# A change to a kernel

A Trainium2 kernel in raw Bass. Each change is traced through the code before it is run; then its result is given, and at the end why.

## The inputs

From the reference program:

~~~python
kernel_name = 'mk_conv_preact_d1_conv_nchw512_015b0d'
_drawn_inputs = setup_inputs
def setup_inputs(seed: int = 0):
    np.random.seed(seed)
    _w = jnp.asarray
    def _rec_inputs():
        import jax
        import jax.numpy as jnp
        _gk = jax.random.key(seed)
        x = -0.0001732 + 1 * jax.random.normal(jax.random.fold_in(_gk, 1), (4, 512, 48, 48), jnp.float32)
        return x
    x = _rec_inputs()
    def _L0_conv_setup():
        import jax, jax.numpy as jnp
        import numpy as np
        HEADS = 8
        key = jax.random.key(seed)
        ks = jax.random.split(key, 6)
        b, c, w, h = (4, 512, 48, 48)
        qc, vc = (512, 512)
        s = 1.0 / np.sqrt(c)
        return {'x': jax.random.normal(ks[0], (b, c, w, h), dtype=jnp.float32), 'Wq': jax.random.normal(ks[1], (qc, c), dtype=jnp.float32) * s, 'Wk': jax.random.normal(ks[2], (qc, c), dtype=jnp.float32) * s, 'Wv': jax.random.normal(ks[3], (vc, c), dtype=jnp.float32) * s, 'Wsc': jax.random.normal(ks[4], (vc, c), dtype=jnp.float32) * s, 'gamma': jax.random.normal(ks[5], (1, vc, 1, 1), dtype=jnp.float32)}
    _L0_conv_all = _L0_conv_setup()
    _L0_conv_in = {k: v for k, v in _L0_conv_all.items() if k in ('Wq', 'Wk', 'Wv', 'Wsc', 'gamma', )}
    del _L0_conv_all
    return {
        "x": x,
        "L0_conv_Wq": _L0_conv_in["Wq"],
        "L0_conv_Wk": _L0_conv_in["Wk"],
        "L0_conv_Wv": _L0_conv_in["Wv"],
        "L0_conv_Wsc": _L0_conv_in["Wsc"],
        "L0_conv_gamma": _L0_conv_in["gamma"],
    }
def setup_inputs(seed=0):
    import zlib
    import numpy as np
    out = dict(_drawn_inputs(seed))
    spreads = {}
    factors = {}
    for name, (base, spread) in spreads.items():
        noise = np.random.default_rng([zlib.crc32(name.encode()), seed]).standard_normal(out[name].shape)
        drawn = base * np.exp(spread * noise) if base else spread * noise
        out[name] = jnp.asarray(drawn.astype(out[name].dtype))
    for name, factor in factors.items():
        out[name] = (out[name] * factor).astype(out[name].dtype)
    return out
~~~

## The kernel

This version passes the check below. Parts that the changes do not touch are left out, as marked.

~~~python
from contextlib import ExitStack
import concourse.bass as bass
from concourse import mybir
F32 = mybir.dt.float32
F16 = mybir.dt.float16
BF16 = mybir.dt.bfloat16
ALU = mybir.AluOpType
ACT = mybir.ActivationFunctionType
AX = mybir.AxisListType
P = 128
BATCH, C, N = 4, 512, 48 * 48
HEADS = 8
D = C // HEADS
CT = C // P
PAIRS = HEADS // 2
CH = 384
NCH = N // CH
QT = CH // P
MT = N // P
KT = N // CH
V1 = 2 * D + 1
AW = D + 1
OW = AW + 1
PB = 4
GROUP = C // 32
EPS = 1e-5
WS = 64.0
QS = 8.0
ONE = 256.0
SS = QS * QS
BLOCKS = BATCH * PAIRS
CHUNKS = BLOCKS * NCH
DS = MT // 2
STEPS = CHUNKS * MT
TOPS = CHUNKS * MT
LEAD = MT + 4
KH, DH, DL, QH, QL = range(5)
AHEAD = (("k", 0), ("k", 1), ("k", 2), ("k", 3), ("k", 4), ("k", 5), ("q", 0), ("v", 0), ("v", 1),
         ("v", 2), ("v", 3), ("v", 4), ("v", 5), ("q", 1), ("q", 2), ("q", 3), ("q", 4), ("q", 5))
FIRST = tuple(("k", c) for c in range(NCH)) + (("q", 0),)
BESIDE = (("q", 1), ("v", 0), ("v", 1), ("v", 2), ("v", 3), ("v", 4), ("v", 5), ("q", 2), ("q", 3),
          ("q", 4), ("q", 5))
def slot_unit(n, m):
    if m == DS - 1:
        return None
    if m < 2:
        return ("sc", n)
    g, c = divmod(n, NCH)
    if g + 1 == BLOCKS:
        return None
    kind, part = AHEAD[3 * c + m // 2 - 1]
    return (kind, g + 1, part)
def root_unit(n, m):
    g, c = divmod(n, NCH)
    if m == DS - 1 and g % PAIRS == 1 and g // PAIRS + 1 < BATCH and c in (1, 2):
        return ("r", g // PAIRS + 1, c - 1)
    return None
def units():
    out = [("r", 0, 0), ("r", 0, 1)]
    out += [(kind, 0, c) for kind, c in FIRST + BESIDE]
    out.append(("c", 0))
    for n in range(CHUNKS):
        for m in range(DS):
            if m == 0 and n >= 2:
                out.append(("f", n - 2))
            if m % 2 == 1 and slot_unit(n, m):
                out.append(slot_unit(n, m))
            if m == DS - 1 and n + 1 < CHUNKS:
                out.append(("c", n + 1))
            if root_unit(n, m):
                out.append(root_unit(n, m))
    out += [("f", CHUNKS - 2), ("f", CHUNKS - 1)]
    return out
UNITS = units()
PLACE = {u: i for i, u in enumerate(UNITS)}
BY_ACT = ("k", "c")
LEFT = {}
for _u in UNITS:
    LEFT[_u] = 1 + sum(1 for x in LEFT if (x[0] in BY_ACT) == (_u[0] in BY_ACT))
UPPER = {u: i + 1 for i, u in enumerate(u for u in UNITS if u[0] in "qv")}
KCOUNT = {u: i + 1 for i, u in enumerate(u for u in UNITS if u[0] == "k")}
OPENING = 2 + len(FIRST) + len(BESIDE) + 1
def build(nc, x, wq, wk, wv, wsc, gamma, out):
    ctx = ExitStack()
    with ctx:
        def sb(name, shape, dt):
            return ctx.enter_context(nc.sbuf_tensor(name, shape, dt))
        def sem(name):
            return ctx.enter_context(nc.semaphore(name))
        QK = sb("QK", [P, 2, 5, N], F16)
        V = sb("V", [P, 2, MT, 2 * V1], F16)
        X = sb("X", [P, 2, 2, CT, N], F16)
        WT = sb("WT", [P, 4, 2, CT, C], F16)
        PE32 = sb("PE32", [P, PB, 2 * CH], F32)
        PLO = sb("PLO", [P, PB, 2 * CH], F16)
        KF = sb("KF", [P, (MT + 2) * P], F32)
        DF = sb("DF", [P, CH], F32)
# ... lines 98 to 101 left out
        MXC = sb("MXC", [P, CH], F32)
        CR = sb("CR", [P, CH], F16)
        ones = sb("ones", [P, P], F16)
        c16 = sb("c16", [P, QT, P], F16)
        identf = sb("identf", [P, P], F32)
        identh = sb("identh", [P, P], F16)
        gmat = sb("gmat", [P, P], F32)
# ... lines 109 to 111 left out
        stat = sb("stat", [P, CT, NCH * 6], F32)
        mv = sb("mv", [P, CT, 2], F32)
        gam = sb("gam", [P, PAIRS], F32)
        gn = sb("gn", [P, 11, CT], F32)
        gn_mean, gn_dev, gn_sq, gn_var, gn_ve, gn_root, gn_r, gn_a, gn_b, gn_rstd, gn_bias = (
            gn[:, i, :] for i in range(11))
        SL = [ctx.enter_context(nc.psum_tensor(f"SL{i}", [P, 2, 512], F32)) for i in range(2)]
        MX = ctx.enter_context(nc.psum_tensor("MX", [P, 2, 512], F32))
        OB = ctx.enter_context(nc.psum_tensor("OB", [P, 512], F32))
        PJ = ctx.enter_context(nc.psum_tensor("PJ", [P, 512], F32))
        SLB = [SL[i][:, h, :] for i in range(2) for h in range(2)]
        wnat = QK[:, :, :, :].rearrange("p a i n -> p (a i n)").bitcast(F32)[:, 0:4 * CT * C].rearrange(
            "p (w t c) -> p w t c", w=4, t=CT)
        first = X[:, 1, :, :, :].rearrange("p a t n -> p (a t n)").bitcast(F32).rearrange(
            "p (c t n) -> p c t n", c=NCH, t=CT)
        def bank(u):
            i = PLACE[u]
            if i < 2 or i >= OPENING - 1:
                return PJ
            return (PJ, *SLB)[(i - 2) % 5]
        def same_bank_before(u):
            i = PLACE[u]
            if i == 0:
                return None
            if i < 2 or i >= OPENING:
                return UNITS[i - 1]
            if i == OPENING - 1:
                return UNITS[max(k for k in range(i) if bank(UNITS[k]) is PJ)]
            if i - 2 == 0:
                return UNITS[1]
            return UNITS[i - 5] if i - 5 >= 2 else None
        s_const = sem("s_const")
        s_wld = [sem(f"s_wld{i}") for i in range(4)]
        s_gam = sem("s_gam")
        s_cc0 = sem("s_cc0")
        s_w = sem("s_w")
        s_wh = sem("s_wh")
        s_wf = sem("s_wf")
        s_x0 = [sem(f"s_x0{i}") for i in range(NCH)]
        s_pj = sem("s_pj")
        s_pja = sem("s_pja")
        s_pjd = sem("s_pjd")
        s_upper = sem("s_upper")
# ... lines 155 to 172 left out
        s_ld = [sem(f"s_ld{i}") for i in range(3)]
        s_st = [sem(f"s_st{i}") for i in range(3)]
        s_gx = sem("s_gx")
        s_gst = sem("s_gst")
        s_gt = sem("s_gt")
        s_gh = sem("s_gh")
        s_gl = sem("s_gl")
        s_gno = sem("s_gno")
        s_gv = sem("s_gv")
        s_gn = sem("s_gn")
        s_gn0 = sem("s_gn0")
        s_gs = sem("s_gs")
        s_rstd = sem("s_rstd")
        block = ctx.enter_context(nc.Block())
        def rows_of(n):
            g, c = divmod(n, NCH)
            b, j = divmod(g, PAIRS)
            return slice(b * C + j * P, b * C + (j + 1) * P), slice(c * CH, (c + 1) * CH)
        def stats_part(n, m):
            g, c = divmod(n, NCH)
            if g % PAIRS or g // PAIRS + 1 == BATCH or not 3 <= m < 3 + CT:
                return None
            return (g // PAIRS, c, m - 3)
        def norm_part(n, m, late):
            g, c = divmod(n, NCH)
            if g % PAIRS != 2 or g // PAIRS + 1 == BATCH or not 0 <= m - late < CT:
                return None
            return (g // PAIRS, c, m - late)
        @block.sync
        def _(sp):
            def load_piece(b, p):
                rows = x[b * C:(b + 1) * C, :].rearrange("(t p) n -> p t n", p=P)
                sp.dma_start(gx[:, :, :], rows[:, :, p * CH:(p + 1) * CH]).then_inc(s_gx, 16)
            def load_x(n):
                rows, cols = rows_of(n)
                if n >= 3:
                    sp.wait_ge(s_st[n % 3], 16 * (n // 3))
                sp.dma_start(xr[:, n % 3, :], x[rows, cols]).then_inc(s_ld[n % 3], 16)
            def store(n):
                rows, cols = rows_of(n)
                sp.wait_ge(s_fo, n + 1)
                sp.dma_start(out[rows, cols], xr[:, n % 3, :]).then_inc(s_st[n % 3], 16)
            rows = x[0:C, :].rearrange("(t p) n -> p t n", p=P)
            for c in range(NCH):
                sp.dma_start(first[:, c, :, :], rows[:, :, c * CH:(c + 1) * CH]).then_inc(s_x0[c], 16)
                if c in (1, 3, 4, 5):
                    w = (1, 3, 4, 5).index(c)
                    src = (wk, wq, wv, wsc)[w].rearrange("(t p) c -> p t c", p=P)
                    sp.dma_start(wnat[:, w, :, :], src).then_inc(s_wld[w], 16)
            for j in range(PAIRS):
                sp.dma_start(gam[:, j:j + 1], gamma[j * P:(j + 1) * P].rearrange("(p o) -> p o", o=1)
                             ).then_inc(s_gam, 16)
            load_x(0)
            for n in range(CHUNKS):
                g, c = divmod(n, NCH)
                b, j = divmod(g, PAIRS)
                if j == 0 and b + 1 < BATCH:
                    if c:
                        sp.wait_ge(s_gst, NCH * (b + 1) + c)
                    elif b:
                        sp.wait_ge(s_gno, NCH * b)
                    load_piece(b + 1, c)
                if j == 2 and b + 1 < BATCH:
                    if c:
                        sp.wait_ge(s_gno, NCH * b + c)
                    else:
                        sp.wait_ge(s_gst, NCH * (b + 2))
                    load_piece(b + 1, c)
                if n >= 2:
# ... lines 242 to 246 left out
            for s in range(3):
                sp.wait_ge(s_st[s], 16 * (CHUNKS // 3))
        @block.tensor
        def _(pe):
            PARTS3 = [(0, 0), (0, 1), (1, 0)]
            WEIGHT = {"k": 0, "q": 1, "sc": 3}
            def left(u):
                if u[0] in BY_ACT:
                    pe.wait_ge(s_pja, LEFT[u])
                else:
                    pe.wait_ge(s_pjd, LEFT[u])
            def project(u, lo=0, hi=2):
                kind, dst = u[0], bank(u)
                if kind == "sc":
                    g, c = divmod(u[1], NCH)
                else:
                    g, c = u[1], u[2]
                b, j = divmod(g, PAIRS)
                if lo == 0:
                    if same_bank_before(u):
                        left(same_bank_before(u))
                    if b == 0 and PLACE[u] < OPENING:
                        pe.wait_ge(s_gl, NCH if kind == "v" else c + 1)
                    if b and j == 0 and kind == "k":
                        pe.wait_ge(s_gno, NCH * b)
                terms = [(wp, p, t) for t in range(CT) for wp, p in PARTS3]
                if kind == "v":
                    work = [(i, *x) for i in range(QT) for x in terms]
                else:
                    work = [(0, *x) for x in terms]
                half = len(work) // 2
                for i, wp, p, t in work[lo * half:hi * half]:
                    edge = dict(start=(wp, p, t) == terms[0], stop=(wp, p, t) == terms[-1])
                    if kind == "v":
                        m = c * QT + i
                        last = pe.matmul(dst[:, i * P:(i + 1) * P], X[:, b % 2, p, t, m * P:(m + 1) * P],
                                         WT[:, 2, wp, t, j * P:(j + 1) * P], **edge)
                    else:
                        last = pe.matmul(dst[:, 0:CH], WT[:, WEIGHT[kind], wp, t, j * P:(j + 1) * P],
                                         X[:, b % 2, p, t, c * CH:(c + 1) * CH], **edge)
                if hi == 2:
                    last.then_inc(s_pj, 1)
            def root(u):
                left(same_bank_before(u)) if same_bank_before(u) else None
                pe.wait_ge(s_gv, 3 * u[1] + 1 + u[2])
                pe.matmul(PJ[:, 0:CT], gmat[:, :], gn_var if u[2] else mv[:, :, 0], start=True,
                          stop=True).then_inc(s_pj, 1)
            def shift_rows(n):
                u = ("c", n)
                left(same_bank_before(u))
                pe.wait_ge(s_cc, 3 * n + 3)
                for i in range(QT):
                    last = pe.matmul(PJ[:, i * P:(i + 1) * P], c16[:, i, :], identh[:, :], start=True, stop=True)
                last.then_inc(s_pj, 1)
            def turn(n):
                u = ("f", n)
                left(same_bank_before(u))
                pe.wait_ge(s_wt, n + 1)
                for i in range(QT):
                    last = pe.transpose(PJ[:, i * P:(i + 1) * P], attn[:, n % 2, i * P:(i + 1) * P], identf[:, :])
                last.then_inc(s_pj, 1)
            def top(U):
                n, k = divmod(U, MT)
                g, c = divmod(n, NCH)
                i, t = divmod(k, KT)
                if k == 0:
                    left(("q", g, c))
                    left(("k", g, NCH - 1))
                if U:
                    pe.wait_ge(s_mxf, U)
                if U % 2:
                    pe.wait_ge(s_mxc, U // 2 + 1)
                for h in range(2):
                    r = slice(h * D, (h + 1) * D)
                    last = pe.matmul(MX[:, h, 0:CH], QK[r, g % 2, QH, c * CH + i * P:c * CH + (i + 1) * P],
                                     QK[r, g % 2, KH, t * CH:(t + 1) * CH], start=True, stop=True)
                last.then_inc(s_mx, 1)
            def score(n, k):
                g, c = divmod(n, NCH)
                s = n * MT + k
                if s >= 2:
                    pe.wait_ge(s_exp, s - 1)
                else:
                    for u in UNITS[OPENING - 6:OPENING - 1]:
                        left(u)
                if k == 0:
                    pe.wait_ge(s_pja, LEFT["c", n])
                    pe.wait_ge(s_dk, KCOUNT["k", g, NCH - 1])
                q = slice(c * CH, (c + 1) * CH)
                keys = slice(k * P, (k + 1) * P)
# ... lines 337 to 341 left out
                for a, b in ((DH, QH), (DL, QH), (DH, QL)):
                    for h in range(2):
                        r = slice(h * D, (h + 1) * D)
                        last = pe.matmul(SL[k % 2][:, h, 0:CH], QK[r, g % 2, a, keys], QK[r, g % 2, b, q],
                                         start=False, stop=a == DH and b == QL, skip_group_check=True)
                last.then_inc(s_score, 1)
            def weigh(s):
                n, k = divmod(s, MT)
# ... lines 350 to 355 left out
                for h in range(2):
                    for i in range(QT):
# ... lines 358 to 362 left out
                                  skip_group_check=True)
                        pe.matmul(acc[:, 0:D], upper, v[:, 0:D], start=False, stop=False, skip_group_check=True)
                        last = pe.matmul(acc, PLO[:, s % PB, p0:p0 + P], v[:, D:V1], start=False,
                                         stop=k == MT - 1 and h == 1 and i == QT - 1, skip_group_check=True)
                last.then_inc(s_av, 1)
            pe.wait_ge(s_const, 3)
            for w in range(4):
                pe.wait_ge(s_wld[w], 16)
                for t in range(CT):
                    n = w * CT + t
                    if n >= 4:
                        pe.wait_ge(s_wf, n - 3)
                    for o in range(CT):
                        last = pe.transpose(SLB[n % 4][:, o * P:(o + 1) * P], wnat[:, w, o, t * P:(t + 1) * P],
                                            identf[:, :])
                    last.then_inc(s_w, 1)
            root(("r", 0, 0))
            root(("r", 0, 1))
            pe.wait_ge(s_wf, 16)
            for kind, c in FIRST:
                project((kind, 0, c))
            for i, (kind, c) in enumerate(BESIDE):
                project((kind, 0, c))
                top(2 * i)
                top(2 * i + 1)
            pe.wait_ge(s_const, 8)
            shift_rows(0)
            for n in range(CHUNKS):
                for m in range(DS):
                    s = n * MT + 2 * m
                    U = s + LEAD
                    if U < TOPS:
                        top(U)
# ... lines 396 to 416 left out
        def _(act):
            def keys_diff_upper(u):
                g, c = u[1], u[2]
                act.wait_ge(s_df, KCOUNT[u])
                act.activation(QK[:, g % 2, DH, c * CH:(c + 1) * CH], DF[:, :], ACT.Copy).then_inc(s_dh, 1)
            def leave(u):
                kind = u[0]
                if kind not in "kqv":
                    return
                g, c = u[1], u[2]
                src = bank(u)[:, 0:CH]
                act.wait_ge(s_pj, PLACE[u] + 1)
                if kind == "k":
                    act.activation(KF[:, 2 * P + c * CH:2 * P + (c + 1) * CH], src, ACT.Copy,
                                   scale=QS / WS).then_inc(s_kf, 1)
                    act.activation(QK[:, g % 2, KH, c * CH:(c + 1) * CH], src, ACT.Copy,
                                   scale=QS / WS).then_inc(s_pja, 1)
                if kind == "q":
                    act.activation(QK[:, g % 2, QH, c * CH:(c + 1) * CH], src, ACT.Copy,
                                   scale=QS / WS).then_inc(s_upper, 1)
                if kind == "v":
                    vv = V[:, g % 2, c * QT:(c + 1) * QT, :].rearrange("p a (h x) -> p a h x", x=V1)
                    act.activation(vv[:, :, :, D:2 * D], src.rearrange("p (a h d) -> p a h d", a=QT, h=2),
                                   ACT.Copy, scale=QS / WS).then_inc(s_upper, 1)
            def shift_rows(n):
                act.wait_ge(s_pj, PLACE["c", n] + 1)
                act.activation(CR[:, :], PJ[:, 0:CH], ACT.Copy).then_inc(s_pja, 1)
            def exps(s):
                act.wait_ge(s_score, s + 1)
                if s >= PB:
                    act.wait_ge(s_av, s - PB + 1)
                act.activation(PE32[:, s % PB, :].rearrange("p (h n) -> p h n", h=2), SL[s % 2][:, :, 0:CH],
                               ACT.Exp, scale=1.0 / SS).then_inc(s_exp, 1)
            def top_copy(U):
                act.wait_ge(s_mx, U + 1)
                if U:
                    act.wait_ge(s_mxr, U // 2)
                act.activation(MXC[:, :], MX[:, 1, 0:CH], ACT.Copy).then_inc(s_mxc, 1)
            def evacuate(n):
                act.wait_ge(s_av, (n + 1) * MT)
                if n:
                    act.wait_ge(s_wt, n)
                act.activation(Oe[:, :, :, :], OB[:, 0:2 * QT * OW].rearrange(
                    "p (h i x) -> p h i x", h=2, x=OW)[:, :, :, 0:AW], ACT.Copy).then_inc(s_oe, 1)
            for n in range(16):
                act.wait_ge(s_w, n + 1)
                act.activation(WT[:, (0, 1, 2, 3)[n // CT], 0, n % CT, :], SLB[n % 4][:, :], ACT.Copy,
                               scale=WS).then_inc(s_wh, 1)
            act.wait_ge(s_gv, 3)
            act.activation(gn_root, gn_ve, ACT.Sqrt).then_inc(s_gs, 1)
            for c in range(NCH):
                act.wait_ge(s_gt, c + 1)
                act.activation(X[:, 0, 0, :, c * CH:(c + 1) * CH], first[:, c, :, :], ACT.Copy).then_inc(s_gh, 1)
            for i, (kind, c) in enumerate(FIRST):
                leave((kind, 0, c))
                if i:
                    keys_diff_upper(("k", 0, i - 1))
            for i, (kind, c) in enumerate(BESIDE):
                leave((kind, 0, c))
                top_copy(2 * i)
            shift_rows(0)
            for n in range(CHUNKS):
                for m in range(DS):
                    s = n * MT + 2 * m
                    U = s + LEAD
                    if U < TOPS:
                        top_copy(U)
                    before = slot_unit(n, m - 1) if m and m % 2 == 0 else None
# ... lines 485 to 492 left out
                    M = n * DS + m - 2
# ... lines 494 to 497 left out
                    if m == 0 and n and root_unit(n - 1, DS - 1) and root_unit(n - 1, DS - 1)[2] == 1:
                        b = root_unit(n - 1, DS - 1)[1]
                        act.wait_ge(s_gv, 3 * b + 3)
                        act.activation(gn_root, gn_ve, ACT.Sqrt).then_inc(s_gs, 1)
                    if norm_part(n, m, 3):
                        b, c, t = norm_part(n, m, 3)
# ... lines 504 to 506 left out
                        act.activation(gx[:, t, :], gx[:, t, :], ACT.Identity, bias=gn_bias[:, t:t + 1],
                                       scale=gn_rstd[:, t:t + 1]).then_inc(s_gt, 1)
                    if norm_part(n, m, 4):
                        b, c, t = norm_part(n, m, 4)
# ... lines 511 to 515 left out
        def _(dve):
            def leave(u):
                kind = u[0]
                if kind in ("k", "c"):
                    return
                src = bank(u)[:, 0:CH]
                if kind == "q":
                    g, c = u[1], u[2]
                    dve.wait_ge(s_upper, UPPER[u])
                    nc.vector.scalar_tensor_tensor(
                        out=QK[:, g % 2, QL, c * CH:(c + 1) * CH], in0=src, scalar=QS / WS,
                        in1=QK[:, g % 2, QH, c * CH:(c + 1) * CH], op0=ALU.mult, op1=ALU.subtract
                        ).then_inc(s_pjd, 1)
                if kind == "v":
                    g, c = u[1], u[2]
                    dve.wait_ge(s_upper, UPPER[u])
                    vv = V[:, g % 2, c * QT:(c + 1) * QT, :].rearrange("p a (h x) -> p a h x", x=V1)
                    nc.vector.scalar_tensor_tensor(
                        out=vv[:, :, :, 0:D], in0=src.rearrange("p (a h d) -> p a h d", a=QT, h=2),
                        scalar=QS / WS, in1=vv[:, :, :, D:2 * D], op0=ALU.mult, op1=ALU.subtract
                        ).then_inc(s_pjd, 1)
                if kind == "sc":
                    n = u[1]
                    dve.wait_ge(s_ld[n % 3], 16 * (n // 3 + 1))
                    dve.wait_ge(s_pj, PLACE[u] + 1)
                    nc.vector.scalar_tensor_tensor(
                        out=xr[:, n % 3, :], in0=src, scalar=1.0 / WS, in1=xr[:, n % 3, :],
                        op0=ALU.mult, op1=ALU.add).then_inc(s_pjd, 1)
                if kind == "f":
                    n = u[1]
                    j = n // NCH % PAIRS
                    dve.wait_ge(s_pjd, LEFT["sc", n])
                    dve.wait_ge(s_pj, PLACE[u] + 1)
                    nc.vector.scalar_tensor_tensor(
                        out=xr[:, n % 3, :], in0=src, scalar=gam[:, j:j + 1], in1=xr[:, n % 3, :],
                        op0=ALU.mult, op1=ALU.add).then_inc(s_fo, 1)
                    dve.wait_ge(s_fo, n + 1)
                    dve.sem_inc(s_pjd, 1)
            def top(U):
                n, k = divmod(U, MT)
                dve.wait_ge(s_mx, U + 1)
                if U % 2 == 0:
                    nc.vector.tensor_reduce(mx3[:, n % 2, 0, k:k + 1], MX[:, 0, 0:CH], AX.X, ALU.max
                                            ).then_inc(s_mxf, 1)
                else:
                    nc.vector.tensor_reduce(mx3[:, n % 2, :, k], MX[:, :, 0:CH], AX.X, ALU.max).then_inc(s_mxf, 1)
            def top_other(U):
                n, k = divmod(U, MT)
                dve.wait_ge(s_mxc, U // 2 + 1)
                nc.vector.tensor_reduce(mx3[:, n % 2, 1, k:k + 1], MXC[:, :], AX.X, ALU.max).then_inc(s_mxr, 1)
            def shift_parts(n):
                dve.wait_ge(s_mxf, (n + 1) * MT)
                dve.wait_ge(s_mxr, (n + 1) * MT // 2)
                nc.vector.tensor_reduce(cmx[:, :, :], mx3[:, n % 2, :, :].rearrange("p h (i t) -> p h i t", t=KT),
                                        AX.X, ALU.max).then_inc(s_cc, 1)
                dve.wait_ge(s_cc, 3 * n + 1)
                cm = cmx[:, :, :].rearrange("p h i -> p i h")
                upper, lower = c16[:, :, 0:D + 1:D], c16[:, :, 1:D + 2:D]
                nc.vector.tensor_scalar(upper, cm, -1.0 / ONE, None, ALU.mult).then_inc(s_cc, 1)
                dve.wait_ge(s_cc, 3 * n + 2)
                nc.vector.scalar_tensor_tensor(out=lower, in0=cm, scalar=-1.0 / ONE, in1=upper,
                                               op0=ALU.mult, op1=ALU.subtract).then_inc(s_cc, 1)
            def invert(n):
                dve.wait_ge(s_oe, n + 1)
                if n:
                    dve.wait_ge(s_wt, n)
                nc.vector.reciprocal(rc[:, :, :, :], Oe[:, :, :, D:AW]).then_inc(s_rc, 1)
            def aggregate():
                for t in range(CT):
                    last = nc.vector.bn_aggr(mv[:, t, :], stat[:, t, :])
                last.then_inc(s_gv, 1)
            steps = [0]
            def link(ins):
                steps[0] = steps[0] + 1
                ins.then_inc(s_gn, 1)
                dve.wait_ge(s_gn, steps[0])
            def root_mean(b):
                u = ("r", b, 0)
                dve.wait_ge(s_pj, PLACE[u] + 1)
                link(nc.vector.tensor_copy(gn_mean, PJ[:, 0:CT]))
                dve.sem_inc(s_pjd, 1)
                link(nc.vector.tensor_tensor(gn_dev, mv[:, :, 0], gn_mean, ALU.subtract))
                link(nc.vector.tensor_tensor(gn_sq, gn_dev, gn_dev, ALU.mult))
                nc.vector.tensor_tensor(gn_var, gn_sq, mv[:, :, 1], ALU.add).then_inc(s_gv, 1)
            def root_var(b):
                u = ("r", b, 1)
                dve.wait_ge(s_pj, PLACE[u] + 1)
                nc.vector.tensor_scalar(gn_ve, PJ[:, 0:CT], EPS, None, ALU.add).then_inc(s_gv, 1)
                dve.wait_ge(s_gv, 3 * b + 3)
                dve.sem_inc(s_pjd, 1)
            def root_scale(b):
                dve.wait_ge(s_gs, b + 1)
                link(nc.vector.reciprocal(gn_r, gn_root))
                link(nc.vector.tensor_tensor(gn_a, gn_r, gn_r, ALU.mult))
                link(nc.vector.tensor_tensor(gn_b, gn_a, gn_ve, ALU.mult))
                link(nc.vector.tensor_scalar(gn_a, gn_b, -0.5, 1.5, ALU.mult, ALU.add))
                link(nc.vector.tensor_tensor(gn_rstd, gn_r, gn_a, ALU.mult))
                link(nc.vector.tensor_tensor(gn_b, gn_mean, gn_rstd, ALU.mult))
                nc.vector.tensor_scalar(gn_bias, gn_b, -1.0, None, ALU.mult).then_inc(s_rstd, 1)
                dve.wait_ge(s_rstd, b + 1)
            def weights(lo, hi):
                for n in range(lo, hi):
                    dve.wait_ge(s_wh, n + 1)
                    nc.vector.scalar_tensor_tensor(
                        out=WT[:, n // CT, 1, n % CT, :], in0=SLB[n % 4][:, :], scalar=WS,
                        in1=WT[:, n // CT, 0, n % CT, :], op0=ALU.mult, op1=ALU.subtract).then_inc(s_wf, 1)
            nc.vector.memset(gn[:, :, :], 0.0).then_inc(s_gn0, 1)
            for c in range(NCH):
                dve.wait_ge(s_x0[c], 16)
                for t in range(CT):
                    last = nc.vector.bn_stats(stat[:, t, c * 6:c * 6 + 6], first[:, c, t, :])
                last.then_inc(s_gst, 1)
                if c == 3:
                    weights(0, 4)
                if c == 4:
                    weights(4, 8)
            dve.wait_ge(s_gn0, 1)
            dve.wait_ge(s_gst, NCH)
            aggregate()
            weights(8, 12)
            root_mean(0)
            weights(12, 16)
            root_var(0)
            root_scale(0)
            def scale(c):
                for t in range(CT):
                    last = nc.vector.tensor_scalar(
                        first[:, c, t, :], first[:, c, t, :], gn_mean[:, t:t + 1],
                        gn_rstd[:, t:t + 1], ALU.subtract, ALU.mult)
                last.then_inc(s_gt, 1)
            def lower(c):
                dve.wait_ge(s_gh, c + 1)
                nc.vector.tensor_tensor(X[:, 0, 1, :, c * CH:(c + 1) * CH], first[:, c, :, :],
                                        X[:, 0, 0, :, c * CH:(c + 1) * CH], ALU.subtract).then_inc(s_gl, 1)
            scale(0)
            for c in range(1, NCH):
                scale(c)
                lower(c - 1)
            lower(NCH - 1)
            dve.wait_ge(s_gam, 16 * PAIRS)
            nc.vector.tensor_scalar(gam[:, :], gam[:, :], 1.0 / QS, None, ALU.mult).then_inc(s_gam, 1)
            dve.wait_ge(s_gam, 16 * PAIRS + 1)
            for kind, c in FIRST:
                leave((kind, 0, c))
            for i, (kind, c) in enumerate(BESIDE):
                leave((kind, 0, c))
                top(2 * i)
                top_other(2 * i)
                top(2 * i + 1)
                if 2 * i + 2 == MT:
                    dve.wait_ge(s_const, 7)
                    shift_parts(0)
            for n in range(CHUNKS):
                for m in range(DS):
                    s = n * MT + 2 * m
                    U = s + LEAD
                    last = slot_unit(n, m - 1) if m and m % 2 == 0 else None
                    if U < TOPS:
                        top(U)
# ... lines 675 to 688 left out
                    if stats_part(n, m):
# ... lines 690 to 693 left out
                        if t == CT - 1:
                            one.then_inc(s_gst, 1)
                            if p == NCH - 1:
                                dve.wait_ge(s_gst, NCH * (b + 2))
                                aggregate()
                    if m == 7 and n + 1 < CHUNKS:
# ... lines 700 to 710 left out
        def _(pool):
            def keys_diff(u):
                c = u[2]
                pool.wait_ge(s_kf, KCOUNT[u])
                if KCOUNT[u] > 1:
                    pool.wait_ge(s_dk, KCOUNT[u] - 1)
                nc.gpsimd.tensor_tensor(DF[:, :], KF[:, 2 * P + c * CH:2 * P + (c + 1) * CH],
                                        KF[:, c * CH:(c + 1) * CH], ALU.subtract).then_inc(s_df, 1)
            def keys_diff_lower(u):
                g, c = u[1], u[2]
                pool.wait_ge(s_dh, KCOUNT[u])
                nc.gpsimd.tensor_tensor(QK[:, g % 2, DL, c * CH:(c + 1) * CH], DF[:, :],
                                        QK[:, g % 2, DH, c * CH:(c + 1) * CH], ALU.subtract).then_inc(s_dk, 1)
            def divide(n):
                pool.wait_ge(s_rc, n + 1)
                if n >= 2:
                    pool.wait_ge(s_pj, PLACE["f", n - 2] + 1)
                nc.gpsimd.tensor_tensor(
                    attn[:, n % 2, :].rearrange("p (i h d) -> p h i d", h=2, d=D), Oe[:, :, :, 0:D],
                    rc[:, :, :, :].to_broadcast([P, 2, QT, D]), ALU.mult).then_inc(s_wt, 1)
            def split(s):
                pool.wait_ge(s_exp, s + 1)
                nc.gpsimd.tensor_tensor(PLO[:, s % PB, :], PE32[:, s % PB, :],
                                        PE32[:, s % PB, :].bitcast(BF16)[:, 1:4 * CH:2],
                                        ALU.subtract).then_inc(s_rest, 1)
            nc.gpsimd.memset(identf[:, :], 0.0).then_inc(s_cc0, 1)
            nc.gpsimd.memset(identh[:, :], 0.0).then_inc(s_cc0, 1)
            nc.gpsimd.memset(gmat[:, :], 1.0 / GROUP).then_inc(s_cc0, 1)
            pool.wait_ge(s_cc0, 3)
            for mat in (identf, identh):
                nc.gpsimd.affine_select(out=mat[:, :], in_=mat[:, :], compare_op=ALU.not_equal, fill=1.0,
                                        base=0, pattern=[[-1, P]], channel_multiplier=1).then_inc(s_const, 1)
            gm = gmat[:, :].rearrange("p (g i) -> p g i", i=GROUP)
            nc.gpsimd.affine_select(out=gm, in_=gm, compare_op=ALU.is_ge, fill=0.0, base=0,
                                    pattern=[[-GROUP, P // GROUP], [0, GROUP]], channel_multiplier=1
                                    ).then_inc(s_cc0, 1)
            pool.wait_ge(s_cc0, 4)
            nc.gpsimd.affine_select(out=gm, in_=gm, compare_op=ALU.is_ge, fill=0.0, base=GROUP - 1,
                                    pattern=[[GROUP, P // GROUP], [0, GROUP]], channel_multiplier=-1
                                    ).then_inc(s_const, 1)
            nc.gpsimd.memset(V[:, :, :, :].rearrange("p b a (h x) -> p (b a h) x", x=V1)[:, :, 2 * D:V1],
                             1.0).then_inc(s_const, 1)
            nc.gpsimd.memset(KF[:, 0:2 * P], 0.0).then_inc(s_const, 1)
            nc.gpsimd.memset(Oe[:, :, :, :], 0.0).then_inc(s_const, 1)
            nc.gpsimd.memset(c16[:, :, :], 0.0).then_inc(s_const, 1)
            nc.gpsimd.memset(ones[:, :], ONE).then_inc(s_const, 1)
            pool.wait_ge(s_const, 8)
            for c in range(NCH):
                keys_diff(("k", 0, c))
                keys_diff_lower(("k", 0, c))
            for n in range(CHUNKS):
                for m in range(DS):
                    s = n * MT + 2 * m
                    if m == 2 and n:
                        divide(n - 1)
                    M = n * DS + m
# ... lines 767 to 772 left out
                    if norm_part(n, m, 5):
                        b, c, t = norm_part(n, m, 5)
                        pool.wait_ge(s_gh, NCH + CT * (NCH * b + c) + t + 1)
                        one = nc.gpsimd.tensor_tensor(
                            X[:, (b + 1) % 2, 1, t, c * CH:(c + 1) * CH], gx[:, t, :],
# ... lines 778 to 783 left out
def kernel(x, L0_conv_Wq, L0_conv_Wk, L0_conv_Wv, L0_conv_Wsc, L0_conv_gamma):
# ... lines 785 to 796 left out
    args = [nc.dram_tensor(k, a.shape, F32, kind="ExternalInput").ap() for k, a in arrays.items()]
    out = nc.dram_tensor("out", (BATCH * C, N), F32, kind="ExternalOutput").ap()
# ... lines 799 to 802 left out
~~~

## The check

Each version is built for the chip and then run in the instruction-level simulator with its race detector on. The run must end, and the outputs must be finite and agree with the reference within bounds. A version can fail by a data race, a semaphore race, a deadlock, NaN or inf, wrong values, a read of memory that it has not written, or a refusal by the build. The simulator fills memory that was never written with NaN and refuses most reads of bytes that still belong to an earlier tile. The race detector takes semaphore waits and drains, with what follows from them, as order. Queue order serves between TensorE's matmuls and transposes, except in the row-tile case below; on another engine it does not order a compute instruction's write after an earlier compute instruction's read, whatever the distance. It also counts as data races, when nothing orders them, two engines on one PSUM bank and 32-partition quadrant, reads included; two matmuls from different row tiles of one tiling mode into one bank and quadrant; and two Pool instructions in which different Q7 cores both read or both write the same 16 partitions, the cores being counted from each operand's start partition. A wait on an engine's compute instruction covers its earlier compute instructions. Most reads of SBUF or PSUM bytes last written under another tensor's name are refused, padding included.

## Change 1, to the kernel above

~~~diff
--- before.py
+++ after.py
@@ -57,8 +57,9 @@
     return None
 def units():
     out = [("r", 0, 0), ("r", 0, 1)]
-    out += [(kind, 0, c) for kind, c in FIRST + BESIDE]
+    out += [(kind, 0, c) for kind, c in FIRST + BESIDE[:-1]]
     out.append(("c", 0))
+    out.append((BESIDE[-1][0], 0, BESIDE[-1][1]))
     for n in range(CHUNKS):
         for m in range(DS):
             if m == 0 and n >= 2:
@@ -120,26 +121,27 @@
         OB = ctx.enter_context(nc.psum_tensor("OB", [P, 512], F32))
         PJ = ctx.enter_context(nc.psum_tensor("PJ", [P, 512], F32))
         SLB = [SL[i][:, h, :] for i in range(2) for h in range(2)]
-        wnat = QK[:, :, :, :].rearrange("p a i n -> p (a i n)").bitcast(F32)[:, 0:4 * CT * C].rearrange(
+        wnat = QK[:, :, :, :].rearrange("p a i n -> p (a i n)").bitcast(F32)[:, 5 * N - 4 * CT * C:].rearrange(
             "p (w t c) -> p w t c", w=4, t=CT)
         first = X[:, 1, :, :, :].rearrange("p a t n -> p (a t n)").bitcast(F32).rearrange(
             "p (c t n) -> p c t n", c=NCH, t=CT)
+        WB = (OB[:, :], MX[:, 0, :], MX[:, 1, :], PJ[:, :])
         def bank(u):
             i = PLACE[u]
-            if i < 2 or i >= OPENING - 1:
+            if i < 2:
+                return SLB[3 - i]
+            if u == ("c", 0):
+                return OB
+            if i >= OPENING - 1:
                 return PJ
-            return (PJ, *SLB)[(i - 2) % 5]
+            return SLB[(i - 2) % 4]
         def same_bank_before(u):
             i = PLACE[u]
-            if i == 0:
+            if i < 4 or OPENING - 2 <= i < OPENING:
                 return None
-            if i < 2 or i >= OPENING:
-                return UNITS[i - 1]
-            if i == OPENING - 1:
-                return UNITS[max(k for k in range(i) if bank(UNITS[k]) is PJ)]
-            if i - 2 == 0:
-                return UNITS[1]
-            return UNITS[i - 5] if i - 5 >= 2 else None
+            if i < 6:
+                return UNITS[5 - i]
+            return UNITS[i - 4 if i < OPENING else i - 1]
         s_const = sem("s_const")
         s_wld = [sem(f"s_wld{i}") for i in range(4)]
         s_gam = sem("s_gam")
@@ -176,7 +178,7 @@
         s_gst = sem("s_gst")
         s_gt = sem("s_gt")
         s_gh = sem("s_gh")
-        s_gl = sem("s_gl")
+        s_gl = [sem(f"s_gl{i}") for i in range(2)]
         s_gno = sem("s_gno")
         s_gv = sem("s_gv")
         s_gn = sem("s_gn")
@@ -215,10 +217,9 @@
             rows = x[0:C, :].rearrange("(t p) n -> p t n", p=P)
             for c in range(NCH):
                 sp.dma_start(first[:, c, :, :], rows[:, :, c * CH:(c + 1) * CH]).then_inc(s_x0[c], 16)
-                if c in (1, 3, 4, 5):
-                    w = (1, 3, 4, 5).index(c)
-                    src = (wk, wq, wv, wsc)[w].rearrange("(t p) c -> p t c", p=P)
-                    sp.dma_start(wnat[:, w, :, :], src).then_inc(s_wld[w], 16)
+            for w in range(4):
+                src = (wk, wq, wv, wsc)[w].rearrange("(t p) c -> p t c", p=P)
+                sp.dma_start(wnat[:, w, :, :], src).then_inc(s_wld[w], 16)
             for j in range(PAIRS):
                 sp.dma_start(gam[:, j:j + 1], gamma[j * P:(j + 1) * P].rearrange("(p o) -> p o", o=1)
                              ).then_inc(s_gam, 16)
@@ -266,7 +267,12 @@
                     if same_bank_before(u):
                         left(same_bank_before(u))
                     if b == 0 and PLACE[u] < OPENING:
-                        pe.wait_ge(s_gl, NCH if kind == "v" else c + 1)
+                        pe.wait_ge(s_wf, 4 * (2 if kind == "v" else WEIGHT[kind]) + 4)
+                        if kind == "v":
+                            pe.wait_ge(s_gl[0], NCH // 2)
+                            pe.wait_ge(s_gl[1], NCH // 2)
+                        else:
+                            pe.wait_ge(s_gl[c % 2], c // 2 + 1)
                     if b and j == 0 and kind == "k":
                         pe.wait_ge(s_gno, NCH * b)
                 terms = [(wp, p, t) for t in range(CT) for wp, p in PARTS3]
@@ -289,14 +295,14 @@
             def root(u):
                 left(same_bank_before(u)) if same_bank_before(u) else None
                 pe.wait_ge(s_gv, 3 * u[1] + 1 + u[2])
-                pe.matmul(PJ[:, 0:CT], gmat[:, :], gn_var if u[2] else mv[:, :, 0], start=True,
+                pe.matmul(bank(u)[:, 0:CT], gmat[:, :], gn_var if u[2] else mv[:, :, 0], start=True,
                           stop=True).then_inc(s_pj, 1)
             def shift_rows(n):
                 u = ("c", n)
-                left(same_bank_before(u))
+                left(same_bank_before(u)) if same_bank_before(u) else None
                 pe.wait_ge(s_cc, 3 * n + 3)
                 for i in range(QT):
-                    last = pe.matmul(PJ[:, i * P:(i + 1) * P], c16[:, i, :], identh[:, :], start=True, stop=True)
+                    last = pe.matmul(bank(u)[:, i * P:(i + 1) * P], c16[:, i, :], identh[:, :], start=True, stop=True)
                 last.then_inc(s_pj, 1)
             def turn(n):
                 u = ("f", n)
@@ -310,7 +316,7 @@
                 g, c = divmod(n, NCH)
                 i, t = divmod(k, KT)
                 if k == 0:
-                    left(("q", g, c))
+                    pe.wait_ge(s_upper, UPPER["q", g, c])
                     left(("k", g, NCH - 1))
                 if U:
                     pe.wait_ge(s_mxf, U)
@@ -327,7 +333,7 @@
                 if s >= 2:
                     pe.wait_ge(s_exp, s - 1)
                 else:
-                    for u in UNITS[OPENING - 6:OPENING - 1]:
+                    for u in UNITS[OPENING - 6:OPENING - 2]:
                         left(u)
                 if k == 0:
                     pe.wait_ge(s_pja, LEFT["c", n])
@@ -366,27 +372,33 @@
                                          stop=k == MT - 1 and h == 1 and i == QT - 1, skip_group_check=True)
                 last.then_inc(s_av, 1)
             pe.wait_ge(s_const, 3)
-            for w in range(4):
+            def weights(w):
                 pe.wait_ge(s_wld[w], 16)
                 for t in range(CT):
                     n = w * CT + t
                     if n >= 4:
                         pe.wait_ge(s_wf, n - 3)
                     for o in range(CT):
-                        last = pe.transpose(SLB[n % 4][:, o * P:(o + 1) * P], wnat[:, w, o, t * P:(t + 1) * P],
+                        last = pe.transpose(WB[n % 4][:, o * P:(o + 1) * P], wnat[:, w, o, t * P:(t + 1) * P],
                                             identf[:, :])
                     last.then_inc(s_w, 1)
+            weights(0)
             root(("r", 0, 0))
             root(("r", 0, 1))
+            weights(1)
+            for kind, c in FIRST:
+                if kind == "k" and c in (2, 4):
+                    weights(c // 2 + 1)
+                project((kind, 0, c))
             pe.wait_ge(s_wf, 16)
-            for kind, c in FIRST:
-                project((kind, 0, c))
+            pe.wait_ge(s_const, 8)
             for i, (kind, c) in enumerate(BESIDE):
-                project((kind, 0, c))
+                if i == len(BESIDE) - 1:
+                    shift_rows(0)
                 top(2 * i)
+                project((kind, 0, c), 0, 1)
                 top(2 * i + 1)
-            pe.wait_ge(s_const, 8)
-            shift_rows(0)
+                project((kind, 0, c), 1, 2)
             for n in range(CHUNKS):
                 for m in range(DS):
                     s = n * MT + 2 * m
@@ -440,7 +452,7 @@
                                    ACT.Copy, scale=QS / WS).then_inc(s_upper, 1)
             def shift_rows(n):
                 act.wait_ge(s_pj, PLACE["c", n] + 1)
-                act.activation(CR[:, :], PJ[:, 0:CH], ACT.Copy).then_inc(s_pja, 1)
+                act.activation(CR[:, :], bank(("c", n))[:, 0:CH], ACT.Copy).then_inc(s_pja, 1)
             def exps(s):
                 act.wait_ge(s_score, s + 1)
                 if s >= PB:
@@ -458,23 +470,40 @@
                     act.wait_ge(s_wt, n)
                 act.activation(Oe[:, :, :, :], OB[:, 0:2 * QT * OW].rearrange(
                     "p (h i x) -> p h i x", h=2, x=OW)[:, :, :, 0:AW], ACT.Copy).then_inc(s_oe, 1)
-            for n in range(16):
-                act.wait_ge(s_w, n + 1)
-                act.activation(WT[:, (0, 1, 2, 3)[n // CT], 0, n % CT, :], SLB[n % 4][:, :], ACT.Copy,
-                               scale=WS).then_inc(s_wh, 1)
+            def weights(w):
+                for t in range(CT):
+                    act.wait_ge(s_w, w * CT + t + 1)
+                    act.activation(WT[:, w, 0, t, :], WB[t][:, :], ACT.Copy, scale=WS).then_inc(s_wh, 1)
+            def upper(c):
+                act.wait_ge(s_gt, c + 1)
+                act.activation(X[:, 0, 0, :, c * CH:(c + 1) * CH], first[:, c, :, :], ACT.Copy).then_inc(s_gh, 1)
+            weights(0)
             act.wait_ge(s_gv, 3)
             act.activation(gn_root, gn_ve, ACT.Sqrt).then_inc(s_gs, 1)
-            for c in range(NCH):
-                act.wait_ge(s_gt, c + 1)
-                act.activation(X[:, 0, 0, :, c * CH:(c + 1) * CH], first[:, c, :, :], ACT.Copy).then_inc(s_gh, 1)
-            for i, (kind, c) in enumerate(FIRST):
-                leave((kind, 0, c))
+            upper(0)
+            weights(1)
+            upper(1)
+            upper(2)
+            leave(("k", 0, 0))
+            weights(2)
+            upper(3)
+            leave(("k", 0, 1))
+            upper(4)
+            leave(("k", 0, 2))
+            upper(5)
+            leave(("k", 0, 3))
+            weights(3)
+            leave(("k", 0, 4))
+            leave(("k", 0, 5))
+            leave(("q", 0, 0))
+            for i in range(len(BESIDE)):
+                top_copy(2 * i)
                 if i:
-                    keys_diff_upper(("k", 0, i - 1))
-            for i, (kind, c) in enumerate(BESIDE):
-                leave((kind, 0, c))
-                top_copy(2 * i)
+                    leave((BESIDE[i - 1][0], 0, BESIDE[i - 1][1]))
+                if i < NCH:
+                    keys_diff_upper(("k", 0, i))
             shift_rows(0)
+            leave((BESIDE[-1][0], 0, BESIDE[-1][1]))
             for n in range(CHUNKS):
                 for m in range(DS):
                     s = n * MT + 2 * m
@@ -592,7 +621,7 @@
             def root_mean(b):
                 u = ("r", b, 0)
                 dve.wait_ge(s_pj, PLACE[u] + 1)
-                link(nc.vector.tensor_copy(gn_mean, PJ[:, 0:CT]))
+                link(nc.vector.tensor_copy(gn_mean, bank(u)[:, 0:CT]))
                 dve.sem_inc(s_pjd, 1)
                 link(nc.vector.tensor_tensor(gn_dev, mv[:, :, 0], gn_mean, ALU.subtract))
                 link(nc.vector.tensor_tensor(gn_sq, gn_dev, gn_dev, ALU.mult))
@@ -600,7 +629,7 @@
             def root_var(b):
                 u = ("r", b, 1)
                 dve.wait_ge(s_pj, PLACE[u] + 1)
-                nc.vector.tensor_scalar(gn_ve, PJ[:, 0:CT], EPS, None, ALU.add).then_inc(s_gv, 1)
+                nc.vector.tensor_scalar(gn_ve, bank(u)[:, 0:CT], EPS, None, ALU.add).then_inc(s_gv, 1)
                 dve.wait_ge(s_gv, 3 * b + 3)
                 dve.sem_inc(s_pjd, 1)
             def root_scale(b):
@@ -613,30 +642,12 @@
                 link(nc.vector.tensor_tensor(gn_b, gn_mean, gn_rstd, ALU.mult))
                 nc.vector.tensor_scalar(gn_bias, gn_b, -1.0, None, ALU.mult).then_inc(s_rstd, 1)
                 dve.wait_ge(s_rstd, b + 1)
-            def weights(lo, hi):
-                for n in range(lo, hi):
-                    dve.wait_ge(s_wh, n + 1)
+            def weights(w):
+                for t in range(CT):
+                    dve.wait_ge(s_wh, w * CT + t + 1)
                     nc.vector.scalar_tensor_tensor(
-                        out=WT[:, n // CT, 1, n % CT, :], in0=SLB[n % 4][:, :], scalar=WS,
-                        in1=WT[:, n // CT, 0, n % CT, :], op0=ALU.mult, op1=ALU.subtract).then_inc(s_wf, 1)
-            nc.vector.memset(gn[:, :, :], 0.0).then_inc(s_gn0, 1)
-            for c in range(NCH):
-                dve.wait_ge(s_x0[c], 16)
-                for t in range(CT):
-                    last = nc.vector.bn_stats(stat[:, t, c * 6:c * 6 + 6], first[:, c, t, :])
-                last.then_inc(s_gst, 1)
-                if c == 3:
-                    weights(0, 4)
-                if c == 4:
-                    weights(4, 8)
-            dve.wait_ge(s_gn0, 1)
-            dve.wait_ge(s_gst, NCH)
-            aggregate()
-            weights(8, 12)
-            root_mean(0)
-            weights(12, 16)
-            root_var(0)
-            root_scale(0)
+                        out=WT[:, w, 1, t, :], in0=WB[t][:, :], scalar=WS, in1=WT[:, w, 0, t, :],
+                        op0=ALU.mult, op1=ALU.subtract).then_inc(s_wf, 1)
             def scale(c):
                 for t in range(CT):
                     last = nc.vector.tensor_scalar(
@@ -646,25 +657,47 @@
             def lower(c):
                 dve.wait_ge(s_gh, c + 1)
                 nc.vector.tensor_tensor(X[:, 0, 1, :, c * CH:(c + 1) * CH], first[:, c, :, :],
-                                        X[:, 0, 0, :, c * CH:(c + 1) * CH], ALU.subtract).then_inc(s_gl, 1)
+                                        X[:, 0, 0, :, c * CH:(c + 1) * CH], ALU.subtract).then_inc(s_gl[1], 1)
+            nc.vector.memset(gn[:, :, :], 0.0).then_inc(s_gn0, 1)
+            for c in range(NCH):
+                dve.wait_ge(s_x0[c], 16)
+                for t in range(CT):
+                    last = nc.vector.bn_stats(stat[:, t, c * 6:c * 6 + 6], first[:, c, t, :])
+                last.then_inc(s_gst, 1)
+            dve.wait_ge(s_gn0, 1)
+            dve.wait_ge(s_gst, NCH)
+            aggregate()
+            root_mean(0)
+            root_var(0)
+            root_scale(0)
             scale(0)
-            for c in range(1, NCH):
-                scale(c)
-                lower(c - 1)
-            lower(NCH - 1)
+            weights(0)
+            scale(1)
+            scale(2)
+            lower(1)
+            weights(1)
+            scale(3)
+            lower(3)
+            scale(4)
+            weights(2)
+            scale(5)
+            lower(5)
+            weights(3)
             dve.wait_ge(s_gam, 16 * PAIRS)
             nc.vector.tensor_scalar(gam[:, :], gam[:, :], 1.0 / QS, None, ALU.mult).then_inc(s_gam, 1)
             dve.wait_ge(s_gam, 16 * PAIRS + 1)
             for kind, c in FIRST:
                 leave((kind, 0, c))
-            for i, (kind, c) in enumerate(BESIDE):
-                leave((kind, 0, c))
+            for i in range(len(BESIDE)):
                 top(2 * i)
                 top_other(2 * i)
+                if i:
+                    leave((BESIDE[i - 1][0], 0, BESIDE[i - 1][1]))
                 top(2 * i + 1)
                 if 2 * i + 2 == MT:
                     dve.wait_ge(s_const, 7)
                     shift_parts(0)
+            leave((BESIDE[-1][0], 0, BESIDE[-1][1]))
             for n in range(CHUNKS):
                 for m in range(DS):
                     s = n * MT + 2 * m
@@ -755,6 +788,10 @@
             nc.gpsimd.memset(c16[:, :, :], 0.0).then_inc(s_const, 1)
             nc.gpsimd.memset(ones[:, :], ONE).then_inc(s_const, 1)
             pool.wait_ge(s_const, 8)
+            for c in range(0, NCH, 2):
+                pool.wait_ge(s_gh, c + 1)
+                nc.gpsimd.tensor_tensor(X[:, 0, 1, :, c * CH:(c + 1) * CH], first[:, c, :, :],
+                                        X[:, 0, 0, :, c * CH:(c + 1) * CH], ALU.subtract).then_inc(s_gl[0], 1)
             for c in range(NCH):
                 keys_diff(("k", 0, c))
                 keys_diff_lower(("k", 0, c))
~~~

### Trace

1. Hunks in order.
- `units()`: `("c",0)` moves ahead of the last BESIDE unit.
- `wnat` moves to the tail of QK. `WB` is new: OB, both MX banks, PJ.
- `bank` and `same_bank_before` are rewritten.
- `s_gl` becomes two semaphores.
- SP: the weight DMAs follow all x DMAs.
- PE: `project` waits on `s_wf` and split `s_gl`; root and c0 use `bank(u)`; `top` waits `s_upper`; `score` waits on four units; weight transposes interleave with FIRST; BESIDE projections are halved around tops.
- ACT and DVE: reordered opening, leaves one trip late.
- Pool: three new `tensor_tensor` subtractions into `X[:,0,1]`.

2. Unit indices. r0=0, r1=1, k0..k5=2..7, q0=8, q1=9, v0..v5=10..15, q2,q3,q4=16..18, c0=19, q5=20. OPENING=2+7+11+1=21, so `OPENING - 1` is q5 and gets PJ; c0 gets OB. PE issues `shift_rows(0)` before `project(q5)` at i=10, so `s_pj` follows PLACE. DVE releases r0, r1, q0, q1, v0..v5, q2..q5; ACT releases k0..k5, c0. Both match LEFT, and `s_upper` matches UPPER.

3. Does every bank wait for its last user? r0 is in SLB[3], r1 in SLB[2]. k0, k1 take SLB[0], SLB[1], both fresh. k2 (index 4, SLB[2]) waits `UNITS[1]`=r1; k3 (SLB[3]) waits `UNITS[0]`=r0; k4 waits k0, and so on by four. q4 (18) is in SLB[0] and waits index 14. c0 and q5 wait on no unit, but OB and PJ last held weights n=12 and n=15, and `pe.wait_ge(s_wf, 16)` precedes BESIDE; the same wait frees MX for `top(0)`. Index 21 waits on q5 in PJ. `score` waits for units 15..18, in SLB[1],[2],[3],[0]. The bank map closes.

4. OB goes from c0 to `weigh`. `score` at k=0 waits `s_pja` for `("c", n)`, so ACT's CR read precedes all later PE work. The accumulator's start flag is left out (partly, in weigh). OB already holds earlier chunk sums when chunk n+1 begins, so stale data and bits in the bank are not new with c0.

5. `wnat`: QK holds 2·5·2304 fp16 = 11520 fp32 = 5N; 8192 are used from 3328, i.e. fp16 offset 6656. w0 covers 6656..10751, w1 10752..14847, w2 14848..18943, w3 to 23039. Is slot 0 written while w2 or w3 is still unread? KH is 0..2303 and DH 2304..4607, both outside. DL is 4608..6911; its c=5 piece meets w0, which PE read before `s_w` 4; Pool gets there through ACT's `s_dh`. QH and QL begin at 6912 and reach 11519, touching only w0 and w1, whose transposes precede q0's `s_pj`. Slot 1 (w2, w3) waits for block 1, long after. It is one tensor name throughout.

6. Weight ring: n≥4 waits `s_wf` n-3, the release of n-4. DVE waits `s_wh` before reading the bank ACT read, so neither meets the other there. k projection waits `s_wf` 4, which covers all four t of w=0 and, through `s_wh`, ACT's uppers. q waits 8, v 12.

7. Deadlock in the opening?
- PE does weights(0), then roots after `s_gv` 1 and 2. DVE aggregates with no weight dependence.
- ACT finishes weights(0), then `s_gv` 3, sqrt, upper(0).
- DVE: scale(0), weights(0) gives `s_wf` 4. PE weights(1) runs on `s_wf` 1..4; ACT weights(1), then upper(1), upper(2).
- DVE lower(1) needs `s_gh` 2: met. DVE weights(1) gives `s_wf` 8.
- PE k0 needs `s_gl[0]` 1 (Pool after `s_gh` 1); k1 needs `s_gl[1]` 1. PE weights(2) needs `s_wf` 5..8: met.
- ACT: leave k0, weights(2), upper(3). DVE lower(3) needs `s_gh` 4: met; DVE weights(2) gives 12.
- PE k2 needs `s_gl[0]` 2 (`s_gh` 3), k3 needs `s_gl[1]` 2; ACT reaches upper(4), upper(5), then leave k3. DVE lower(5) needs `s_gh` 6, which comes after leave k2: met.
- PE weights(3) needs `s_wf` 9..12: met. ACT weights(3), DVE weights(3) give 16. k4 needs Pool's third (`s_gh` 5), k5 DVE's third.
No cycle appears.

8. BESIDE. Trip 0: PE top(0), half of q1, top(1) after `s_mxf` 1 and `s_mxc` 1, second half. ACT `top_copy(0)` and DVE `top(0)` need only `s_mx` 1. Trip 4: v3, index 13, waits unit 9=q1, which DVE releases in its trip 1. Trip 8: DVE has `s_mxf` 18 and `s_mxr` 9, so `shift_parts(0)` runs. Trip 9: top(18) waits UPPER of q1, written by ACT in trip 1. Trip 10: c0 waits `s_cc` 3, from DVE trip 8. ACT's `keys_diff_upper(i)` needs Pool, which needs only `s_gh` up to 5, `s_kf`, `s_dh`, all earlier on ACT.

9. Halves: 12 terms split 6/6; v splits 18/18, inside i=1 (12..23). Intervening tops write MX only, so a `start` there clears MX bits, not the SLB group's; the Trainium skill's PSUM page limits the clearing to the output's bank and quadrants. The flag for i=2 comes after i=1 has ended.

10. `top` used to wait `left(("q", g, c))`, ordering QL's DVE write before `score`. Does that order vanish? For n=0, q0's leave precedes DVE `shift_parts(0)`; PE's `shift_rows(0)` waits `s_cc` 3, and `score` waits ACT's `s_pja` from it. For n=1, q1 leaves in trip 1, and the printed AHEAD slots put later q projections ahead of their chunk's tops. `shift_rows(n)` waits `s_cc` 3n+3, behind that DVE leave; the exact DVE position in the main loop is left out. A next PJ unit also waits on the q's release. This closes on the printed order.

11. Pool reads `first` even chunks after `s_gh`, which follows `s_gt`, so DVE's scaling and ACT's uppers are ordered. Both inputs are SBUF, which Pool may touch. Output chunks are disjoint from DVE's odd ones, and each `s_gl` has one incrementing engine. v waits for both at 3, so later sc reads of X are covered. X[:,1] is rewritten in block 2; ACT's `s_df` waits come after Pool's subtractions. Remaining uses of `s_gl` in omitted lines, if any, cannot be judged.

12. DVE's in-place `scale` follows `bn_stats` reads under `dve.wait_ge(s_gst, NCH)`. `lower` waits `s_gh`, which includes `s_gt`. Nothing opens.

13. No fault was found. The riskiest access is `score` reading QL after `top` dropped its wait, closed by `pe.wait_ge(s_cc, 3 * n + 3)` and `pe.wait_ge(s_pja, LEFT["c", n])`. A pass is forecast, with some doubt from the omitted main-loop lines.

Verdict before the run: it passes the check (chance of passing: 85 in 100).

### Result

The version passed the check. It also gave the right result on a Trainium2 chip.

## Why change 1 passed

A near version failed with a data race:

~~~text
PsumBankConflict: PSUM bank conflict (core 0): PE WRITE(SL0) and the earlier Activation READ(SL0) both use PSUM bank 1, partitions 0-31, and nothing orders them: the earlier instruction is Activation instruction #65 and engine PE is only synchronized with Activation instructions through #64.
Prior Instruction I-61018 : ACT Activation wait:S[s_pj]>=21 out=[dt.float16@QK_set+8832:[[23040, 128], [1, 384]]] in=[dt.float32@SL0_set+512:[[1024, 128], [1, 384]], 0, 0.125, 0] func=ActivationFunctionType.Copy  update:S[s_upper]++1
[cut]
~~~

From that version to this one:

~~~diff
--- before.py
+++ after.py
@@ -131,20 +131,16 @@
             if i < 2:
                 return SLB[3 - i]
-            if i >= OPENING or u[0] == "c":
+            if u == ("c", 0):
+                return OB
+            if i >= OPENING - 1:
                 return PJ
-            return SLB[(i - 2 - (i == OPENING - 1)) % 4]
+            return SLB[(i - 2) % 4]
         def same_bank_before(u):
             i = PLACE[u]
-            if i < 4 or u == ("c", 0):
+            if i < 4 or OPENING - 2 <= i < OPENING:
                 return None
             if i < 6:
                 return UNITS[5 - i]
-            if i < OPENING - 1:
-                return UNITS[i - 4]
-            if i == OPENING - 1:
-                return UNITS[i - 5]
-            if i == OPENING:
-                return ("c", 0)
-            return UNITS[i - 1]
+            return UNITS[i - 4 if i < OPENING else i - 1]
         s_const = sem("s_const")
         s_wld = [sem(f"s_wld{i}") for i in range(4)]
@@ -307,5 +303,5 @@
                 pe.wait_ge(s_cc, 3 * n + 3)
                 for i in range(QT):
-                    last = pe.matmul(PJ[:, i * P:(i + 1) * P], c16[:, i, :], identh[:, :], start=True, stop=True)
+                    last = pe.matmul(bank(u)[:, i * P:(i + 1) * P], c16[:, i, :], identh[:, :], start=True, stop=True)
                 last.then_inc(s_pj, 1)
             def turn(n):
@@ -338,5 +334,5 @@
                     pe.wait_ge(s_exp, s - 1)
                 else:
-                    for u in UNITS[OPENING - 6:OPENING - 1]:
+                    for u in UNITS[OPENING - 6:OPENING - 2]:
                         left(u)
                 if k == 0:
@@ -457,5 +453,5 @@
             def shift_rows(n):
                 act.wait_ge(s_pj, PLACE["c", n] + 1)
-                act.activation(CR[:, :], PJ[:, 0:CH], ACT.Copy).then_inc(s_pja, 1)
+                act.activation(CR[:, :], bank(("c", n))[:, 0:CH], ACT.Copy).then_inc(s_pja, 1)
             def exps(s):
                 act.wait_ge(s_score, s + 1)
~~~

The easiest place to break is the handover of the SL banks from the opening projections to the first scores. `score` for s below 2 overwrites SL banks behind `for u in UNITS[OPENING-6:OPENING-2]`. With OPENING = 21 these are units 15 to 18, which `return SLB[(i - 2) % 4]` puts in SLB[1], [2], [3] and [0]: the last user of every SL bank. q5, unit 20, goes to PJ by `if i >= OPENING - 1:`, and the next PJ user, unit 21, waits for it through `i - 1`.

In the near version q5 got SLB[(20 - 2 - 1) % 4] = SLB[1], while its slice `UNITS[OPENING - 6:OPENING - 1]` gave units 15 to 19. So c0 was awaited and q5 was not. The message fits: the Activation waits `S[s_pj]>=21`, reads SL0 at offset 512, and writes QK at 8832 = 3 × 2304 + 5 × 384, the QH piece of q5. The write is likely the first score's. PE was synchronized through Activation #64, likely c0's copy, which ACT issues just before q5's.

The rule is one PSUM bank and quadrant per engine unless ordered; it comes from the message and from the Trainium skill's PSUM page. The near version on a chip: not run.

The trace in hindsight. The forecast was right. Step 3 decided it: it mapped units 15..18 to all four SL banks and q5 to PJ. Step 13 ranked another access, `score` reading QL, as the riskiest; the near version shows the bank handover was.

Two statements are false. Step 5, "Slot 1 (w2, w3)": slot 1 starts at fp16 11520, so it also holds 11520..14847 of w1. Step 8, Pool "needs only `s_gh` up to 5, `s_kf`, `s_dh`": it also waits `s_const` 8 and its own `s_dk`. Neither opens a fault.

Steps 4 and 10 leaned on left-out lines of `weigh` and the main loops, and step 11 left omitted uses of `s_gl` open; the simulator pass settles these for the checker, and the chip result was right too.

To carry over. When opening units are reassigned to PSUM banks or reordered, recompute the bank of each last user and check that the waits ahead of the first later writer cover those units; an index slice can take in a unit of another bank and miss the real last user.
